# A change to a kernel

A Trainium2 kernel in raw Bass. Each change is traced through the code before it is run; then its result is given, and at the end why.

## The inputs

From the reference program:

~~~python
kernel_name = 'mk_gnn_preln_d2_gnn_r8_6061e9'
~~~

The reference program's inputs, by name, type and shape:

~~~text
x: float32 [6250, 128]
src: int32 [106250]
dst: int32 [106250]
edge_attr_16: float32 [106250, 16]
edge_attr_32: float32 [106250, 32]
L0_gnn_W_src: float32 [128, 128]
L0_gnn_b_src: float32 [128]
L0_gnn_W_dst: float32 [128, 128]
L0_gnn_b_dst: float32 [128]
L0_gnn_W_v: float32 [128, 128]
L0_gnn_b_v: float32 [128]
L1_gnn_W_node: float32 [128, 128]
L1_gnn_fc1: float32 [32, 128]
L1_gnn_b1: float32 [128]
L1_gnn_fc2: float32 [128, 128]
L1_gnn_b2: float32 [128]
L1_gnn_fc3: float32 [128, 128]
L1_gnn_b3: float32 [128]
L1_gnn_W_sh: float32 [16, 128]
L1_gnn_aW1: float32 [160, 128]
L1_gnn_ab1: float32 [128]
L1_gnn_aW2: float32 [128, 128]
L1_gnn_ab2: float32 [128]
L1_gnn_aW3: float32 [128, 8]
L1_gnn_ab3: float32 [8]
L1_gnn_W_out: float32 [128, 128]
~~~

## The kernel

This version passes the check below. Parts that the changes do not touch are left out, as marked.

~~~python
from contextlib import ExitStack
import concourse.bass as bass
from concourse import mybir
F32 = mybir.dt.float32
BF16 = mybir.dt.bfloat16
I32 = mybir.dt.int32
ALU = mybir.AluOpType
ACT = mybir.ActivationFunctionType
AX_X = mybir.AxisListType.X
RMAX = bass.bass_isa.ReduceOp.max
RADD = bass.bass_isa.ReduceOp.add
P = 128
N = 6250
E = 106250
C = 128
NB = -(-N // P)
NBT = NB + 1
NP = NBT * P
IT = 512
TJ = IT // P
NI = (E + NB * (IT - 1)) // IT
# ... lines 22 to 28 stand in the diff
SLOPE = 0.2
# ... lines 30 to 36 stand in the diff
assert NI % U == 0 and NBT % 2 == 0 and (OFF_MAX + IT) <= EP
def item(lap, u, d=0, turn=U):
    v = u + d
    return (lap + v // turn) * turn + v % turn, v % turn, lap + v // turn
def after(i, n):
    return not isinstance(i, int) or i >= n
def ring(s, lap):
    return s % R, lap * (U // R) + s // R
def exists(i, count):
    return not isinstance(i, int) or 0 <= i < count
def hold(eng, passed, *waits):
    for sem, n in waits:
        eng.wait_ge(sem, n)
        eng.sem_inc(passed, 1)
def run_items(eng, step, turns=LAPS, turn=U):
    for lap in (-1, 0):
# ... lines 53 to 57 left out
    for lap in (turns - 1, turns):
        for u in range(turn):
            step(lap, u)
def build(nc, x, src_pad, dst_pad, ea32, ea16, w0cat, b0cat, w1cat, fc1, b1, fc2, b2, fc3, b3, w_sh,
          aw1e, ab1, aw2, ab2, aw3, ab3, w_out, out):
    top = ExitStack()
    with top:
        def sb(name, shape, dt, stack=top):
            return stack.enter_context(nc.sbuf_tensor(name, shape, dt))
        def ps(name, shape, dt=F32, stack=top):
            return stack.enter_context(nc.psum_tensor(name, shape, dt))
        def sem(name, stack=top):
            return stack.enter_context(nc.semaphore(name))
        sp_passed = sem("sp_passed")
        pool_passed = sem("pool_passed")
# ... lines 73 to 80 stand in the diff
        dst_d = [dram(f"dst{l}_d", [NP, 3 * C], BF16) for l in range(2)]
        ea_d = dram("ea_d", [3 * EA, EP], BF16)
        sh_d = dram("sh_d", [3 * SH, EP], BF16)
        msg_d = dram("msg_d", [NI, P, TJ * C], F32)
        ident = sb("ident", [P, P], F32)
        iota_row = sb("iota_row", [P, P], F32)
# ... lines 87 to 92 stand in the diff
        big = sb("big", [P, NBT * 2 * C + NI * TJ * HEADS // 4], F32)
        acc0 = big[:, 0:NBT * 2 * C]
# ... lines 95 to 99 left out
        def norm_vector(eng, chain, source, to_act, from_act, stats, target, relu):
            def link(ins):
                chain[1] += 1
                ins.then_inc(chain[0], 1)
                eng.wait_ge(chain[0], chain[1])
# ... lines 105 to 112 left out
            nc.vector.tensor_scalar(var, var, 1.0 / C, EPS, ALU.mult, ALU.add).then_inc(to_act, 1)
# ... lines 114 to 123 left out
        def index_pass():
            st = ExitStack()
# ... lines 126 to 138 stand in the diff
                first = sb("first", [P, NBT], F32, st)
# ... lines 140 to 145 left out
                s_in = sem("ip_in", st)
                s_const = sem("ip_const", st)
                s_chain = sem("ip_chain", st)
                s_rows = sem("ip_rows", st)
# ... lines 150 to 152 left out
                s_out = sem("ip_out", st)
                s_items = sem("ip_items", st)
                s_back = sem("ip_back", st)
# ... lines 156 to 167 stand in the diff
                            sp.dma_start(base_d[g * P:(g + 1) * P].rearrange("(p k) -> p k", k=1),
                                         base[:, g:g + 1]).then_inc(s_items, 16)
                        sp.wait_ge(s_items, 64)
# ... lines 171 to 177 stand in the diff
                        pool.wait_ge(s_const, 1)
                        nc.gpsimd.affine_select(out=ident[:, :], in_=ident[:, :], compare_op=ALU.not_equal, fill=1.0,
# ... lines 180 to 192 left out
                    def _(dve):
                        chain = [0]
                        def link(ins):
# ... lines 196 to 211 stand in the diff
                            nc.vector.tensor_scalar(junk[:, :], here_f[:, :], float(P * b), 0.0, ALU.is_lt,
                                                    ALU.add, accum_out=count[:, b:b + 1]).then_inc(s_count, 1)
# ... lines 214 to 227 left out
                        for g in range(2):
# ... lines 229 to 236 left out
                            link(nc.vector.scalar_tensor_tensor(out=off, in0=me, scalar=float(IT), in1=off,
                                                                op0=ALU.mult, op1=ALU.add))
                            link(nc.vector.tensor_scalar(table[:, g, 0:1], off, float(OFF_MAX), None, ALU.min))
# ... lines 240 to 245 stand in the diff
            for a, d, k in ((ea32, ea_d, EA), (ea16, sh_d, SH)):
# ... lines 247 to 310 left out
        def node_tables(layer, w_dram, bias_dram):
            st = ExitStack()
            with st:
                pre = f"n{layer}_"
                wcat = sb(pre + "wcat", [P, 3 * C], F32, st)
                bias = sb(pre + "bias", [P, 3 * C], F32, st)
# ... lines 317 to 338 left out
                with nc.Block() as block:
# ... lines 340 to 348 left out
                        def step(lap, u):
                            i, s, _ = item(lap, u, 0, 2)
                            if not exists(i, NBT):
                                return
                            sp.wait_ge(s_row, i + 1)
                            sp.dma_start(rows_d[layer][bass.ds(i * P, P), :], row[:, s, 0:2 * C]).then_inc(s_store[s], 16)
                            sp.wait_ge(s_split, i + 1)
                            sp.dma_start(dst_d[layer][bass.ds(i * P, P), :], split[:, s, :]).then_inc(s_store[s], 16)
# ... lines 357 to 380 left out
                        def step(lap, u):
                            i, s, _ = item(lap, u, 0, 2)
                            if not exists(i, NBT):
                                return
                            if after(i, 2):
                                pool.wait_ge(s_tp, i - 1)
                            nc.gpsimd.tensor_copy(h_b[:, s, :], H[:, bass.ds(i, 1), :].rearrange("p n c -> p (n c)")).then_inc(s_hb, 1)
# ... lines 388 to 401 left out
                    def _(dve):
# ... lines 403 to 429 left out
                        def step(lap, u):
# ... lines 431 to 445 left out
                            nc.vector.tensor_tensor(rest[:, s, :], part, hi, ALU.subtract).then_inc(s_step, 1)
# ... lines 447 to 449 left out
                            nc.vector.tensor_tensor(lo, rest[:, s, :], mid, ALU.subtract).then_inc(s_split, 1)
                        run_items(dve, step, NBT // 2, 2)
        def layer0_edges():
            st = ExitStack()
            with st:
# ... lines 455 to 502 stand in the diff
                    @block.sync
                    def _(sp):
                        def indices(lap, u, d):
                            i, s, lp = item(lap, u, d)
                            if not exists(i, NI):
                                return
                            off = sp.value_load(items_row[0:1, bass.ds(i * 4, 1)], min_val=0, max_val=OFF_MAX)
                            g, gl = ring(s, lp)
                            if after(i, U):
                                hold(sp, sp_passed, (gat[g], 16 * TJ * (gl + 1 - U // R)))
                            sp.dma_start(sidx[s][:, :], src_pad[bass.ds(off, IT)].rearrange("(p j) -> p j", j=TJ)).then_inc(ldi[s], 16)
                        def rows(lap, u, d):
                            i, s, lp = item(lap, u, d)
# ... lines 516 to 518 left out
                            off = sp.value_load(items_row[0:1, bass.ds(i * 4, 1)], min_val=0, max_val=OFF_MAX)
                            row = sp.value_load(items_row[0:1, bass.ds(i * 4 + 1, 1)], min_val=0, max_val=NB * P)
# ... lines 521 to 555 stand in the diff
                                    out=G[:, g, j, :], out_offset=None, in_=rows_d[0][:, :],
# ... lines 557 to 563 stand in the diff
                        def front(lap, u, d):
                            i, s, lp = item(lap, u, d)
                            if not exists(i, NI):
                                return
# ... lines 568 to 574 stand in the diff
                            av = A[b][:, :].rearrange("p (e j) -> p j e", j=TJ)
                            for j in range(TJ):
                                nc.tensor.matmul(av[:, j, :], G[:, g, j, 0:C], ident[:, :], is_transpose=True,
                                                 start=(j == 0), stop=False, skip_group_check=True)
                            for k in range(3):
# ... lines 580 to 773 stand in the diff
                sidx = [sb(f"l1_sidx{k}", [P, TJ], I32, st) for k in range(U)]
                G = sb("l1_G", [P, R, TJ, 2 * C], F32, st)
                lo_t = sb("l1_lo", [P, R, IT], BF16, st)
# ... lines 777 to 779 left out
                oht = sb("l1_oht", [P, R, IT], BF16, st)
# ... lines 781 to 804 left out
                SC = ps("l1_SC", [P, TJ, C], F32, st)
                SP_ = ps("l1_SHP", [P, TJ, C], F32, st)
                LG = ps("l1_LG", [P, TJ, HEADS], F32, st)
# ... lines 808 to 832 left out
                with nc.Block() as block:
                    @block.sync
                    def _(sp):
# ... lines 836 to 853 left out
                        def indices(lap, u, d):
# ... lines 855 to 861 left out
                            sp.dma_start(sidx[s][:, :], src_pad[bass.ds(off, IT)].rearrange("(p j) -> p j", j=TJ)).then_inc(ldi[s], 16)
                        def rows(lap, u, d):
# ... lines 864 to 867 left out
                            off = sp.value_load(items_row[0:1, bass.ds(i * 4, 1)], min_val=0, max_val=OFF_MAX)
                            row = sp.value_load(items_row[0:1, bass.ds(i * 4 + 1, 1)], min_val=0, max_val=NB * P)
                            if after(i, R):
                                hold(sp, sp_passed,
# ... lines 872 to 878 stand in the diff
                                sp.dma_start(t[3 * n:4 * n, g, :], d[0:n, bass.ds(off, IT)]).then_inc(ld[g], 16)
                        def step(lap, u):
                            indices(lap, u, 4)
                            rows(lap, u, 0)
# ... lines 883 to 972 left out
                        def step(lap, u):
                            first(lap, u, 2)
                            second(lap, u, 1)
                            third(lap, u, 0)
# ... lines 977 to 1006 left out
                        def step(lap, u):
                            silu(lap, u, 2, h1p, h1s, h2p, h1_t, H1, 0)
                            silu(lap, u, 2, a1p, a1s, a2p, a1_t, A1, 1)
                            silu(lap, u, 1, h2p, h2s, sc_ready, h2_t, H2, 2)
                            silu(lap, u, 1, a2p, a2s, lg_ready, a2_t, A2, 3)
                            message(lap, u, -1)
                            keep(lap, u, -2)
# ... lines 1014 to 1017 left out
                    def _(dve):
                        done = 0
                        def link(ins):
                            nonlocal done
                            done += 1
                            ins.then_inc(s_cut, 1)
                            dve.wait_ge(s_cut, done)
# ... lines 1025 to 1035 left out
                        def onehot(lap, u, d):
                            i, s, lp = item(lap, u, d)
                            if not exists(i, NI):
                                return
                            g, gl = ring(s, lp)
# ... lines 1041 to 1047 stand in the diff
                            if not exists(i, NI):
                                return
                            b = s % 2
                            g, gl = ring(s, lp)
                            dve.wait_ge(gat[g], 16 * TJ * (gl + 1))
# ... lines 1053 to 1055 left out
                            nc.vector.tensor_tensor(pre_t[:, b, :, :], G[:, g, :, 0:C], SC[:, :, :], ALU.mult).then_inc(t_done, 1)
                            dve.wait_ge(t_done, i + 1)
                            dve.wait_ge(sh_ready, i + 1)
                            nc.vector.tensor_tensor(pre_t[:, b, :, :], pre_t[:, b, :, :], SP_[:, :, :], ALU.add).then_inc(pre_ready, 1)
# ... lines 1060 to 1063 left out
                        def step(lap, u):
                            onehot(lap, u, 3)
                            message(lap, u, 0)
# ... lines 1067 to 1139 left out
                        def link(ins):
                            chain[0] += 1
                            ins.then_inc(s_chain, 1)
                            dve.wait_ge(s_chain, chain[0])
# ... lines 1144 to 1184 left out
                        def step(lap, u):
                            weigh(lap, u, 1)
                            add(lap, u, 0)
# ... lines 1188 to 1237 left out
                        def step(lap, u):
                            i, s, _ = item(lap, u, 0, 2)
                            if not exists(i, NBT):
                                return
                            if after(i, 2):
                                pool.wait_ge(s_tp, i - 1)
                            nc.gpsimd.tensor_copy(a_b[:, s, :], acc1[:, bass.ds(i * C, C)]).then_inc(s_ab, 1)
# ... lines 1245 to 1259 left out
                        def step(lap, u):
                            i, s, _ = item(lap, u, 0, 2)
                            if not exists(i, NBT):
                                return
                            dve.wait_ge(s_pp, i + 1)
                            mine = H[:, bass.ds(i, 1), :].rearrange("p n c -> p (n c)")
                            nc.vector.tensor_tensor(mine, mine, pp[s][:, :], ALU.add).then_inc(s_sum, 1)
# ... lines 1267 to 1285 left out
    def pad(a, shape, at, fill=0):
# ... lines 1287 to 1292 left out
    dst_pad = pad(dst, (EP + 2,), (1,), NO_NODE)
    dst_pad[0] = -1
# ... lines 1295 to 1318 left out
~~~

## The check

Each version is built for the chip and then run in the instruction-level simulator with its race detector on. The run must end, and the outputs must be finite and agree with the reference within bounds. A version can fail by a data race, a semaphore race, a deadlock, NaN or inf, wrong values, a read of memory that it has not written, or a refusal by the build. The simulator fills memory that was never written with NaN and refuses most reads of bytes that still belong to an earlier tile. The race detector takes semaphore waits and drains, with what follows from them, as order. Queue order serves between TensorE's matmuls and transposes, except in the row-tile case below; on another engine it does not order a compute instruction's write after an earlier compute instruction's read, whatever the distance. It also counts as data races, when nothing orders them, two engines on one PSUM bank and 32-partition quadrant, reads included; two matmuls from different row tiles of one tiling mode into one bank and quadrant; and two Pool instructions in which different Q7 cores both read or both write the same 16 partitions, the cores being counted from each operand's start partition. A wait on an engine's compute instruction covers its earlier compute instructions. Most reads of SBUF or PSUM bytes last written under another tensor's name are refused, padding included.

## Change 1, to the kernel above

~~~diff
--- before.py
+++ after.py
@@ -22,7 +22,6 @@
 OFF_MAX = -(-E // IT) * IT
 EQ = -(-(OFF_MAX + IT) // P)
 EP = EQ * P
-SEL_DVE = 3
 HEADS = 8
 EA = 32
 SH = 16
@@ -30,7 +29,7 @@
 EPS = 1e-5
 FAR = -3.0e38
 NO_NODE = 8191
-OFF_RANGE = 16384.0
+CODE = (127 + 7) * P
 U = 8
 R = 4
 LAPS = NI // U
@@ -73,8 +72,7 @@
         def dram(name, shape, dt):
             return nc.dram_tensor(name, shape, dt).ap()
         pen_d = dram("pen_d", [EP], BF16)
-        low_d = dram("low_d", [EP], BF16)
-        pair_d = dram("pair_d", [EP, 2], F32)
+        code_d = dram("code_d", [EP], BF16)
         items_d = dram("items_d", [NI, 4], I32)
         base_d = dram("base_d", [NI], F32)
         rows_d = [dram(f"rows{l}_d", [NP, 2 * C], F32) for l in range(2)]
@@ -87,6 +85,8 @@
         iota_col = sb("iota_col", [P, 2], F32)
         items_row = sb("items_row", [1, NI * 4], I32)
         base_bc = sb("base_bc", [P, NI], F32)
+        mine_bc = sb("mine_bc", [P, NI], F32)
+        ident_b = sb("ident_b", [P, P], BF16)
         local = sb("local", [P, NI * TJ], F32)
         X = sb("X", [P, NBT, C], F32)
         H = sb("H", [P, NBT, C], F32)
@@ -126,13 +126,13 @@
             with st:
                 before = sb("before", [P, EQ], I32, st)
                 here = sb("here", [P, EQ], I32, st)
-                behind = sb("behind", [P, EQ], I32, st)
                 here_f = sb("here_f", [P, EQ], F32, st)
                 flag = sb("flag", [P, EQ], F32, st)
                 pen = sb("pen", [P, EQ], BF16, st)
-                low_i = sb("low_i", [P, EQ], I32, st)
-                low = sb("low", [P, EQ], BF16, st)
-                pair = sb("pair", [P, EQ, 2], F32, st)
+                code_i = sb("code_i", [P, EQ], I32, st)
+                code = sb("code", [P, EQ], BF16, st)
+                mine_f = sb("mine_f", [P, NI], F32, st)
+                mine_i = sb("mine_i", [P, NI], I32, st)
                 junk = sb("junk", [P, EQ], BF16, st)
                 count = sb("count", [P, NBT], F32, st)
                 ones = sb("ones", [P, P], F32, st)
@@ -156,12 +156,11 @@
                 with nc.Block() as block:
                     @block.sync
                     def _(sp):
-                        for k, t in enumerate((before, here, behind)):
+                        for k, t in enumerate((before, here)):
                             sp.dma_start(t[:, :], dst_pad[k:k + EP].rearrange("(p q) -> p q", q=EQ)).then_inc(s_in, 16)
-                        sp.wait_ge(s_rows, 3)
+                        sp.wait_ge(s_rows, 2)
                         sp.dma_start(pen_d.rearrange("(p q) -> p q", q=EQ), pen[:, :]).then_inc(s_out, 16)
-                        sp.dma_start(low_d.rearrange("(p q) -> p q", q=EQ), low[:, :]).then_inc(s_out, 16)
-                        sp.dma_start(pair_d.rearrange("(p q) k -> p q k", q=EQ), pair[:, :, :]).then_inc(s_out, 16)
+                        sp.dma_start(code_d.rearrange("(p q) -> p q", q=EQ), code[:, :]).then_inc(s_out, 16)
                         sp.wait_ge(s_table, 2)
                         for g in range(2):
                             sp.dma_start(items_d[g * P:(g + 1) * P, :], table[:, g, :]).then_inc(s_items, 16)
@@ -171,7 +170,7 @@
                         sp.dma_start(items_row[:, :], items_d.rearrange("(a i) k -> a (i k)", a=1)).then_inc(s_back, 16)
                         sp.dma_start(base_bc[:, :], base_d.partition_broadcast(P)).then_inc(s_back, 16)
                         sp.wait_ge(s_back, 32)
-                        sp.wait_ge(s_out, 48)
+                        sp.wait_ge(s_out, 32)
                     @block.gpsimd
                     def _(pool):
                         nc.gpsimd.memset(ident[:, :], 0.0).then_inc(s_const, 1)
@@ -196,16 +195,13 @@
                             chain[0] += 1
                             ins.then_inc(s_chain, 1)
                             dve.wait_ge(s_chain, chain[0])
-                        dve.wait_ge(s_in, 48)
+                        dve.wait_ge(s_in, 32)
                         link(nc.vector.tensor_tensor(flag[:, :], here[:, :], before[:, :], ALU.not_equal))
                         nc.vector.tensor_scalar(pen[:, :], flag[:, :], FAR, None, ALU.mult).then_inc(s_rows, 1)
-                        link(nc.vector.tensor_scalar(low_i[:, :], here[:, :], P - 1, None, ALU.bitwise_and))
-                        nc.vector.tensor_copy(low[:, :], low_i[:, :]).then_inc(s_rows, 1)
+                        link(nc.vector.tensor_scalar(code_i[:, :], here[:, :], float(CODE), None, ALU.add))
+                        link(nc.vector.tensor_scalar(code_i[:, :], code_i[:, :], 16, None, ALU.logical_shift_left))
+                        nc.vector.tensor_copy(code[:, :], code_i[:, :].bitcast(F32)).then_inc(s_rows, 1)
                         link(nc.vector.tensor_copy(here_f[:, :], here[:, :]))
-                        nc.vector.tensor_copy(pair[:, :, 0], here_f[:, :])
-                        link(nc.vector.tensor_tensor(flag[:, :], here[:, :], behind[:, :], ALU.is_equal))
-                        nc.vector.scalar_tensor_tensor(out=pair[:, :, 1], in0=flag[:, :], scalar=OFF_RANGE,
-                                                       in1=here_f[:, :], op0=ALU.mult, op1=ALU.add).then_inc(s_rows, 1)
                         for b in range(NBT):
                             if b:
                                 dve.wait_ge(s_count, b)
@@ -240,6 +236,13 @@
                             link(nc.vector.tensor_scalar(table[:, g, 1:2], nb, float(P), None, ALU.mult))
                             link(nc.vector.tensor_scalar(table[:, g, 2:3], nb, float(2 * C), None, ALU.mult))
                             nc.vector.tensor_scalar(base[:, g:g + 1], nb, float(P), None, ALU.mult).then_inc(s_table, 1)
+                        nc.vector.tensor_copy(ident_b[:, :], ident[:, :])
+                        dve.wait_ge(s_back, 32)
+                        link(nc.vector.tensor_scalar(mine_f[:, :], base_bc[:, :], iota_col[:, 0:1], float(CODE),
+                                                     ALU.add, ALU.add))
+                        link(nc.vector.tensor_copy(mine_i[:, :], mine_f[:, :]))
+                        link(nc.vector.tensor_scalar(mine_i[:, :], mine_i[:, :], 16, None, ALU.logical_shift_left))
+                        nc.vector.tensor_copy(mine_bc[:, :], mine_i[:, :].bitcast(F32))
         def split_attributes():
             cols = EP // (P // SH) // 8
             chunks = []
@@ -455,48 +458,42 @@
                 sidx = [sb(f"l0_sidx{k}", [P, TJ], I32, st) for k in range(U)]
                 G = sb("l0_G", [P, R, TJ, 2 * C], F32, st)
                 lo_t = sb("l0_lo", [P, R, IT], BF16, st)
-                pen_t = sb("l0_pen", [P, R, IT], BF16, st)
+                pen_t = sb("l0_pen", [P, R, IT + 2], BF16, st)
                 fd_t = sb("l0_fd", [P, R, 3 * C], BF16, st)
-                pair_t = sb("l0_pair", [P, R, TJ, 2], F32, st)
-                ends_t = sb("l0_ends", [P, U, TJ], F32, st)
+                dst_i = sb("l0_dst", [P, NI * TJ], I32, st)
                 oht = sb("l0_oht", [P, R, IT], BF16, st)
-                e_t = sb("l0_e", [P, R, IT + 1], F32, st)
+                e_t = sb("l0_e", [P, 2, IT], F32, st)
                 q_t = sb("l0_q", [P, 2, IT], F32, st)
-                w_t = sb("l0_w", [P, 2, IT], F32, st)
-                c_t = sb("l0_c", [P, 2, IT], F32, st)
-                wv_t = sb("l0_wv", [P, 2, IT], F32, st)
-                s_t = sb("l0_s", [P, 2, IT], F32, st)
-                r_t = sb("l0_r", [P, 2, IT], F32, st)
-                sel = sb("l0_sel", [P, 2, TJ, P], F32, st)
-                sr_e = sb("l0_sre", [P, 2, TJ, 2 * C], F32, st)
+                top_t = sb("l0_top", [P, 2, IT], F32, st)
+                w_t = sb("l0_w", [P, R, IT + 2], F32, st)
+                oh_e = sb("l0_ohe", [P, 2, TJ, P], F32, st)
+                we_t = sb("l0_we", [P, 2, TJ, 2 * C], F32, st)
+                rest_of = sb("l0_rest_of", [P, R], F32, st)
                 A = [ps(f"l0_A{k}", [P, IT], F32, st) for k in range(2)]
-                V = [ps(f"l0_V{k}", [P, IT], F32, st) for k in range(2)]
-                sr_p = [ps(f"l0_srp{k}", [P, 2, 2 * C], F32, st) for k in range(2)]
-                accp = ps("l0_accp", [P, 2 * C], F32, st)
+                W = [ps(f"l0_W{k}", [P, TJ, C], F32, st) for k in range(2)]
+                OH = ps("l0_OH", [P, TJ, P], F32, st)
+                accp = [ps(f"l0_accp{k}", [P, IT], F32, st) for k in range(2)]
                 ldi = [sem(f"l0_ldi{k}", st) for k in range(U)]
                 ld = [sem(f"l0_ld{k}", st) for k in range(R)]
                 gat = [sem(f"l0_gat{k}", st) for k in range(R)]
+                dst_here = sem("l0_dst_here", st)
                 oht_ready = sem("l0_oht_ready", st)
-                pairs_done = sem("l0_pairs_done", st)
                 a_ready = sem("l0_a_ready", st)
-                v_ready = sem("l0_v_ready", st)
                 a_copied = sem("l0_a_copied", st)
                 e_ready = sem("l0_e_ready", st)
-                carry_ready = sem("l0_carry_ready", st)
                 q_ready = sem("l0_q_ready", st)
+                top_ready = sem("l0_top_ready", st)
+                drop_ready = sem("l0_drop_ready", st)
                 gap_ready = sem("l0_gap_ready", st)
-                up_ready = sem("l0_up_ready", st)
-                down_ready = sem("l0_down_ready", st)
                 w_ready = sem("l0_w_ready", st)
-                c_ready = sem("l0_c_ready", st)
+                wt_ready = sem("l0_wt_ready", st)
+                oh_ready = sem("l0_oh_ready", st)
+                ohe_ready = sem("l0_ohe_ready", st)
+                rest_ready = sem("l0_rest_ready", st)
+                we_ready = sem("l0_we_ready", st)
                 wv_ready = sem("l0_wv_ready", st)
-                s_ready = sem("l0_s_ready", st)
-                r_ready = sem("l0_r_ready", st)
-                srt_ready = sem("l0_srt_ready", st)
-                sre_ready = sem("l0_sre_ready", st)
-                sel_pool = sem("l0_sel_pool", st)
-                sel_dve = sem("l0_sel_dve", st)
                 accp_ready = sem("l0_accp_ready", st)
+                acc_scaled = sem("l0_acc_scaled", st)
                 acc_done = sem("l0_acc_done", st)
                 zeroed = sem("l0_zeroed", st)
                 with nc.Block() as block:
@@ -521,35 +518,25 @@
                             if after(i, R):
                                 hold(sp, sp_passed,
                                      (a_ready, i - R + 1),
-                                     (gap_ready, i - R + 1),
-                                     (pairs_done, 2 * (i - R + 1)))
-                            sp.dma_start(lo_t[:, g, :], low_d[bass.ds(off, IT)].partition_broadcast(P)).then_inc(ld[g], 16)
-                            sp.dma_start(pen_t[:, g, :], pen_d[bass.ds(off, IT)].partition_broadcast(P)).then_inc(ld[g], 16)
+                                     (top_ready, i - R + 1))
+                            sp.dma_start(lo_t[:, g, :], code_d[bass.ds(off, IT)].partition_broadcast(P)).then_inc(ld[g], 16)
+                            sp.dma_start(pen_t[:, g, 0:IT], pen_d[bass.ds(off, IT)].partition_broadcast(P)).then_inc(ld[g], 16)
                             sp.dma_start(fd_t[:, g, :], dst_d[0][bass.ds(row, P), :]).then_inc(ld[g], 16)
-                            sp.dma_start(pair_t[:, g, :, :], pair_d[bass.ds(off, IT), :].rearrange("(p j) k -> p j k", j=TJ)).then_inc(ld[g], 16)
+                            sp.dma_start(dst_i[:, bass.ds(i * TJ, TJ)],
+                                         dst_pad[bass.ds(off + 1, IT)].rearrange("(p j) -> p j", j=TJ)).then_inc(dst_here, 16)
                         def step(lap, u):
                             indices(lap, u, 4)
                             rows(lap, u, 0)
                         run_items(sp, step)
                     @block.gpsimd
                     def _(pool):
-                        def select(lap, u, d):
-                            i, s, _ = item(lap, u, d)
-                            if not exists(i, NI):
-                                return
-                            hold(pool, pool_passed, (pairs_done, 2 * (i + 1)))
-                            if after(i, 2):
-                                hold(pool, pool_passed, (accp_ready, i - 1))
-                            for j in range(SEL_DVE, TJ):
-                                nc.gpsimd.tensor_scalar(sel[:, s % 2, j, :], iota_row[:, :], ends_t[:, s, j:j + 1], None,
-                                                        ALU.is_equal).then_inc(sel_pool, 1)
                         def gather(lap, u, d):
                             i, s, lp = item(lap, u, d)
                             if not exists(i, NI):
                                 return
                             g, _ = ring(s, lp)
                             if after(i, R):
-                                hold(pool, pool_passed, (v_ready, i - R + 1))
+                                hold(pool, pool_passed, (wv_ready, i - R + 1))
                             hold(pool, pool_passed, (ldi[s], 16 * (lp + 1)))
                             for j in range(TJ):
                                 nc.gpsimd.indirect_dma_start(
@@ -557,7 +544,6 @@
                                     in_offset=bass.IndirectOffsetOnAxis(ap=sidx[s][:, j:j + 1], axis=0)).then_inc(gat[g], 16)
                         def step(lap, u):
                             gather(lap, u, 4)
-                            select(lap, u, -1)
                         run_items(pool, step)
                     @block.tensor
                     def _(pe):
@@ -568,7 +554,7 @@
                             b = s % 2
                             g, gl = ring(s, lp)
                             pe.wait_ge(gat[g], 16 * TJ * (gl + 1))
-                            pe.wait_ge(ld[g], 64 * (gl + 1))
+                            pe.wait_ge(ld[g], 48 * (gl + 1))
                             pe.wait_ge(oht_ready, i + 1)
                             if after(i, 2):
                                 pe.wait_ge(a_copied, i - 1)
@@ -580,194 +566,204 @@
                                 last = nc.tensor.matmul(A[b][:, :], fd_t[:, g, k * C:(k + 1) * C], oht[:, g, :],
                                                         start=False, stop=(k == 2), skip_group_check=True)
                             last.then_inc(a_ready, 1)
-                        def values(lap, u, d):
-                            i, s, lp = item(lap, u, d)
-                            if not exists(i, NI):
-                                return
-                            g, gl = ring(s, lp)
-                            vv = V[s % 2][:, :].rearrange("p (e j) -> p j e", j=TJ)
-                            pe.wait_ge(gat[g], 16 * TJ * (gl + 1))
-                            if after(i, 2):
+                        def turn(lap, u, d):
+                            i, s, lp = item(lap, u, d)
+                            if not exists(i, NI):
+                                return
+                            b = s % 2
+                            g, _ = ring(s, lp)
+                            ov = oht[:, g, :].rearrange("p (e j) -> p j e", j=TJ)
+                            wv = w_t[:, g, 0:IT].rearrange("p (e j) -> p j e", j=TJ)
+                            if after(i, 1):
+                                pe.wait_ge(ohe_ready, i)
+                            for j in range(TJ):
+                                last = nc.tensor.matmul(OH[:, j, :], ov[:, j, :], ident_b[:, :],
+                                                        start=(j == 0), stop=(j == TJ - 1), skip_group_check=True)
+                            last.then_inc(oh_ready, 1)
+                            pe.wait_ge(w_ready, i + 1)
+                            if after(i, 2):
+                                pe.wait_ge(we_ready, i - 1)
                                 pe.wait_ge(wv_ready, i - 1)
                             for j in range(TJ):
-                                last = nc.tensor.matmul(vv[:, j, :], G[:, g, j, C:2 * C], ident[:, :], is_transpose=True,
+                                last = nc.tensor.matmul(W[b][:, j, :], wv[:, j, :], ident[:, :], is_transpose=True,
                                                         start=(j == 0), stop=(j == TJ - 1), skip_group_check=True)
-                            last.then_inc(v_ready, 1)
-                        def turn(lap, u, d):
-                            i, s, _ = item(lap, u, d)
-                            if not exists(i, NI):
-                                return
-                            b = s % 2
-                            pe.wait_ge(s_ready, i + 1)
-                            pe.wait_ge(r_ready, i + 1)
-                            if after(i, 1):
-                                pe.wait_ge(sre_ready, 2 * i)
+                            last.then_inc(wt_ready, 1)
+                        def collect(lap, u, d):
+                            i, s, lp = item(lap, u, d)
+                            if not exists(i, NI):
+                                return
+                            b = s % 2
+                            g, _ = ring(s, lp)
+                            pe.wait_ge(ohe_ready, i + 1)
+                            pe.wait_ge(we_ready, i + 1)
+                            pe.wait_ge(wv_ready, i + 1)
+                            if after(i, 2):
+                                pe.wait_ge(acc_done, i - 1)
+                            nc.tensor.matmul(accp[b][:, 2 * C:3 * C], w_t[:, g, IT:IT + 1].to_broadcast([P, P]), ident[:, :],
+                                             is_transpose=True, start=True, stop=True, skip_group_check=True)
                             for j in range(TJ):
-                                for k, t in enumerate((s_t, r_t)):
-                                    tv = t[:, b, :].rearrange("p (e j) -> p j e", j=TJ)
-                                    last = nc.tensor.matmul(sr_p[j // 2][:, j % 2, k * C:(k + 1) * C], tv[:, j, :],
-                                                            ident[:, :], is_transpose=True,
-                                                            start=(j % 2 == 0 and k == 0), stop=(j % 2 == 1 and k == 1),
-                                                            skip_group_check=True)
-                                if j % 2:
-                                    last.then_inc(srt_ready, 1)
-                        def collect(lap, u, d):
-                            i, s, _ = item(lap, u, d)
-                            if not exists(i, NI):
-                                return
-                            b = s % 2
-                            pe.wait_ge(sel_dve, i + 1)
-                            pe.wait_ge(sel_pool, (TJ - SEL_DVE) * (i + 1))
-                            pe.wait_ge(sre_ready, 2 * (i + 1))
-                            if after(i, 1):
-                                pe.wait_ge(acc_done, i)
-                            for j in range(TJ):
-                                last = nc.tensor.matmul(accp[:, :], sel[:, b, j, :], sr_e[:, b, j, :],
-                                                        start=(j == 0), stop=(j == TJ - 1))
+                                last = nc.tensor.matmul(accp[b][:, 0:2 * C], oh_e[:, b, j, :], we_t[:, b, j, :],
+                                                        start=(j == 0), stop=(j == TJ - 1), skip_group_check=True)
                             last.then_inc(accp_ready, 1)
                         def step(lap, u):
+                            turn(lap, u, 0)
+                            collect(lap, u, -1)
                             front(lap, u, 2)
-                            turn(lap, u, -1)
-                            collect(lap, u, -2)
-                            values(lap, u, 1)
                         run_items(pe, step)
                     @block.scalar
                     def _(act):
-                        act.wait_ge(zeroed, 5)
                         def bring(lap, u, d):
                             i, s, _ = item(lap, u, d)
                             if not exists(i, NI):
                                 return
                             act.wait_ge(a_ready, i + 1)
+                            if after(i, 2):
+                                act.wait_ge(gap_ready, i - 1)
+                            nc.scalar.activation(e_t[:, s % 2, :], A[s % 2][:, :], ACT.Copy).then_inc(a_copied, 1)
+                        def exps(lap, u, d):
+                            i, s, lp = item(lap, u, d)
+                            if not exists(i, NI):
+                                return
+                            g, _ = ring(s, lp)
+                            act.wait_ge(drop_ready, i + 1)
+                            act.wait_ge(gap_ready, i + 1)
+                            nc.scalar.activation(w_t[:, g, 0:IT + 1], w_t[:, g, 0:IT + 1], ACT.Exp).then_inc(w_ready, 1)
+                        def onehots(lap, u, d):
+                            i, s, lp = item(lap, u, d)
+                            if not exists(i, NI):
+                                return
+                            b = s % 2
+                            g, _ = ring(s, lp)
+                            act.wait_ge(oh_ready, i + 1)
+                            if after(i, 2):
+                                act.wait_ge(accp_ready, i - 1)
+                            nc.scalar.activation(oh_e[:, b, :, :], OH[:, :, :], ACT.Copy).then_inc(ohe_ready, 1)
                             if after(i, R):
-                                act.wait_ge(gap_ready, i - R + 2)
-                            nc.scalar.activation(e_t[:, s % R, 1:IT + 1], A[s % 2][:, :], ACT.Copy).then_inc(a_copied, 1)
-                        def exps(lap, u, d):
+                                act.wait_ge(acc_scaled, i - R + 1)
+                            nc.scalar.activation(rest_of[:, g:g + 1], oht[:, g, 0:1], ACT.Copy, scale=-1.0,
+                                                 bias=1.0).then_inc(rest_ready, 1)
+                        def weights(lap, u, d):
                             i, s, _ = item(lap, u, d)
                             if not exists(i, NI):
                                 return
                             b = s % 2
-                            act.wait_ge(gap_ready, i + 1)
-                            if after(i, 2):
-                                act.wait_ge(r_ready, i - 1)
-                                act.wait_ge(s_ready, i - 1)
-                            nc.scalar.activation(c_t[:, b, :], w_t[:, b, :], ACT.Relu).then_inc(up_ready, 1)
-                            act.wait_ge(up_ready, i + 1)
-                            nc.scalar.activation(w_t[:, b, :], w_t[:, b, :], ACT.Relu, scale=-1.0).then_inc(down_ready, 1)
-                            nc.scalar.activation(c_t[:, b, :], c_t[:, b, :], ACT.Exp, scale=-1.0).then_inc(c_ready, 1)
-                            act.wait_ge(down_ready, i + 1)
-                            nc.scalar.activation(w_t[:, b, :], w_t[:, b, :], ACT.Exp, scale=-1.0).then_inc(w_ready, 1)
-                        def evacuate(lap, u, d):
-                            i, s, _ = item(lap, u, d)
-                            if not exists(i, NI):
-                                return
-                            b = s % 2
+                            act.wait_ge(wt_ready, i + 1)
                             if after(i, 2):
                                 act.wait_ge(accp_ready, i - 1)
-                            for k in range(2):
-                                act.wait_ge(srt_ready, 2 * i + k + 1)
-                                nc.scalar.activation(sr_e[:, b, 2 * k:2 * k + 2, :], sr_p[k][:, :, :],
-                                                     ACT.Copy).then_inc(sre_ready, 1)
-                        def step(lap, u):
+                            nc.scalar.activation(we_t[:, b, :, 0:C], W[b][:, :, :], ACT.Copy).then_inc(we_ready, 1)
+                        def step(lap, u):
+                            exps(lap, u, 0)
+                            onehots(lap, u, 0)
+                            weights(lap, u, 0)
                             bring(lap, u, 2)
-                            evacuate(lap, u, -1)
-                            exps(lap, u, 1)
                         run_items(act, step)
                     @block.vector
                     def _(dve):
-                        for t in (acc0, e_t[:, :, :], q_t[:, :, :], s_t[:, :, :], r_t[:, :, :]):
+                        for t in (acc0, q_t[:, :, :], pen_t[:, :, IT:IT + 2]):
                             nc.vector.memset(t, 0.0).then_inc(zeroed, 1)
-                        dve.wait_ge(zeroed, 5)
+                        dve.wait_ge(zeroed, 3)
                         def onehot(lap, u, d):
                             i, s, lp = item(lap, u, d)
                             if not exists(i, NI):
                                 return
                             g, gl = ring(s, lp)
-                            dve.wait_ge(ld[g], 64 * (gl + 1))
+                            dve.wait_ge(ld[g], 48 * (gl + 1))
                             if after(i, R):
                                 dve.wait_ge(a_ready, i - R + 1)
-                            if after(i, U):
-                                dve.wait_ge(sel_pool, (TJ - SEL_DVE) * (i - U + 1))
-                                dve.wait_ge(sel_dve, i - U + 1)
-                            nc.vector.tensor_scalar(oht[:, g, :], lo_t[:, g, :], iota_col[:, 0:1], None,
+                                dve.wait_ge(oh_ready, i - R + 1)
+                                dve.wait_ge(rest_ready, i - R + 1)
+                            nc.vector.tensor_scalar(oht[:, g, :], lo_t[:, g, :], mine_bc[:, bass.ds(i, 1)], None,
                                                     ALU.is_equal).then_inc(oht_ready, 1)
-                            mine = base_bc[:, bass.ds(i, 1)].to_broadcast([P, TJ])
-                            nc.vector.tensor_tensor(local[:, bass.ds(i * TJ, TJ)], pair_t[:, g, :, 0], mine,
-                                                    ALU.subtract).then_inc(pairs_done, 1)
-                            nc.vector.tensor_tensor(ends_t[:, s, :], pair_t[:, g, :, 1], mine,
-                                                    ALU.subtract).then_inc(pairs_done, 1)
-                        def maximum(lap, u, d):
-                            i, s, lp = item(lap, u, d)
-                            if not exists(i, NI):
-                                return
-                            b = s % 2
-                            g, gl = ring(s, lp)
-                            e = e_t[:, g, 1:IT + 1]
+                        def leaky(lap, u, d):
+                            i, s, _ = item(lap, u, d)
+                            if not exists(i, NI):
+                                return
+                            e = e_t[:, s % 2, :]
                             dve.wait_ge(a_copied, i + 1)
                             nc.vector.scalar_tensor_tensor(out=e, in0=e, scalar=SLOPE, in1=e,
                                                            op0=ALU.mult, op1=ALU.max).then_inc(e_ready, 1)
-                            if after(i, 1):
-                                dve.wait_ge(gap_ready, i)
-                            nc.vector.tensor_copy(e_t[:, g, 0:1], e_t[:, (g - 1) % R, IT:IT + 1]).then_inc(carry_ready, 1)
-                            dve.wait_ge(ld[g], 64 * (gl + 1))
+                        def running(lap, u, d):
+                            i, s, lp = item(lap, u, d)
+                            if not exists(i, NI):
+                                return
+                            b = s % 2
+                            g, gl = ring(s, lp)
+                            dve.wait_ge(ld[g], 48 * (gl + 1))
                             dve.wait_ge(e_ready, i + 1)
-                            dve.wait_ge(carry_ready, i + 1)
-                            nc.vector.tensor_tensor_scan(q_t[:, b, :], e_t[:, g, 0:IT], pen_t[:, g, :],
-                                                         q_t[:, 1 - b, IT - 1:IT], ALU.max, ALU.add).then_inc(q_ready, 1)
+                            nc.vector.tensor_tensor_scan(q_t[:, b, :], pen_t[:, g, 0:IT], e_t[:, b, :],
+                                                         q_t[:, 1 - b, IT - 1:IT], ALU.add, ALU.max).then_inc(q_ready, 1)
+                        def back(lap, u, d):
+                            i, s, lp = item(lap, u, d)
+                            if not exists(i, NI):
+                                return
+                            b = s % 2
+                            g, _ = ring(s, lp)
                             dve.wait_ge(q_ready, i + 1)
-                            if after(i, 2):
-                                dve.wait_ge(s_ready, i - 1)
-                                dve.wait_ge(wv_ready, i - 1)
-                            nc.vector.tensor_tensor(w_t[:, b, :], e, q_t[:, b, :], ALU.subtract).then_inc(gap_ready, 1)
-                        def sums(lap, u, d):
-                            i, s, _ = item(lap, u, d)
-                            if not exists(i, NI):
-                                return
-                            b = s % 2
-                            dve.wait_ge(w_ready, i + 1)
-                            dve.wait_ge(v_ready, i + 1)
-                            if after(i, 2):
-                                dve.wait_ge(r_ready, i - 1)
-                            nc.vector.tensor_tensor(wv_t[:, b, :], w_t[:, b, :], V[b][:, :], ALU.mult).then_inc(wv_ready, 1)
-                            dve.wait_ge(c_ready, i + 1)
-                            if after(i, 2):
-                                dve.wait_ge(srt_ready, 2 * (i - 1))
-                            if after(i, 1):
-                                dve.wait_ge(s_ready, i)
-                                dve.wait_ge(r_ready, i)
-                            nc.vector.tensor_tensor_scan(s_t[:, b, :], c_t[:, b, :], w_t[:, b, :],
-                                                         s_t[:, 1 - b, IT - 1:IT], ALU.mult, ALU.add).then_inc(s_ready, 1)
-                            dve.wait_ge(wv_ready, i + 1)
-                            nc.vector.tensor_tensor_scan(r_t[:, b, :], c_t[:, b, :], wv_t[:, b, :],
-                                                         r_t[:, 1 - b, IT - 1:IT], ALU.mult, ALU.add).then_inc(r_ready, 1)
-                        def select(lap, u, d):
-                            i, s, _ = item(lap, u, d)
-                            if not exists(i, NI):
-                                return
-                            dve.wait_ge(pairs_done, 2 * (i + 1))
+                            nc.vector.tensor_tensor_scan(top_t[:, b, ::-1], pen_t[:, g, IT:0:-1], q_t[:, b, ::-1],
+                                                         FAR, ALU.add, ALU.max).then_inc(top_ready, 1)
+                        def gap(lap, u, d):
+                            i, s, lp = item(lap, u, d)
+                            if not exists(i, NI):
+                                return
+                            b = s % 2
+                            g, _ = ring(s, lp)
+                            dve.wait_ge(top_ready, i + 1)
+                            if after(i, R):
+                                dve.wait_ge(accp_ready, i - R + 1)
+                            nc.vector.tensor_scalar(w_t[:, g, IT:IT + 1], q_t[:, 1 - b, IT - 1:IT], top_t[:, b, 0:1], 0.0,
+                                                    ALU.subtract, ALU.min).then_inc(drop_ready, 1)
+                            nc.vector.tensor_tensor(w_t[:, g, 0:IT], e_t[:, b, :], top_t[:, b, :],
+                                                    ALU.subtract).then_inc(gap_ready, 1)
+                        def weigh(lap, u, d):
+                            i, s, lp = item(lap, u, d)
+                            if not exists(i, NI):
+                                return
+                            b = s % 2
+                            g, gl = ring(s, lp)
+                            dve.wait_ge(gat[g], 16 * TJ * (gl + 1))
+                            dve.wait_ge(wt_ready, i + 1)
                             if after(i, 2):
                                 dve.wait_ge(accp_ready, i - 1)
-                            nc.vector.tensor_tensor(sel[:, s % 2, 0:SEL_DVE, :],
-                                                    iota_row[:, :].unsqueeze(1).to_broadcast([P, SEL_DVE, P]),
-                                                    ends_t[:, s, 0:SEL_DVE].unsqueeze(2).to_broadcast([P, SEL_DVE, P]),
-                                                    ALU.is_equal).then_inc(sel_dve, 1)
-                        def add(lap, u, d):
-                            i, s, _ = item(lap, u, d)
-                            if not exists(i, NI):
-                                return
+                            nc.vector.tensor_tensor(we_t[:, b, :, C:2 * C], W[b][:, :, :], G[:, g, :, C:2 * C],
+                                                    ALU.mult).then_inc(wv_ready, 1)
+                        def scale(lap, u, d):
+                            i, s, lp = item(lap, u, d)
+                            if not exists(i, NI):
+                                return None
+                            b = s % 2
+                            g, _ = ring(s, lp)
                             at = dve.value_load(items_row[0:1, bass.ds(i * 4 + 2, 1)], min_val=0, max_val=NB * 2 * C)
+                            mine = acc0[:, bass.ds(at, 2 * C)]
+                            dve.wait_ge(rest_ready, i + 1)
                             dve.wait_ge(accp_ready, i + 1)
                             if after(i, 1):
                                 dve.wait_ge(acc_done, i)
-                            mine = acc0[:, bass.ds(at, 2 * C)]
-                            nc.vector.tensor_tensor(mine, mine, accp[:, :], ALU.add).then_inc(acc_done, 1)
-                        def step(lap, u):
+                            both = mine.rearrange("p (k c) -> p k c", k=2)
+                            nc.vector.scalar_tensor_tensor(out=both,
+                                                           in0=accp[b][:, 2 * C:3 * C].unsqueeze(1).to_broadcast([P, 2, C]),
+                                                           scalar=rest_of[:, g:g + 1], in1=both,
+                                                           op0=ALU.max, op1=ALU.mult).then_inc(acc_scaled, 1)
+                            return mine
+                        def add(lap, u, d, mine):
+                            i, s, _ = item(lap, u, d)
+                            if not exists(i, NI):
+                                return
+                            dve.wait_ge(acc_scaled, i + 1)
+                            nc.vector.tensor_tensor(mine, mine, accp[s % 2][:, 0:2 * C], ALU.add).then_inc(acc_done, 1)
+                        def step(lap, u):
+                            leaky(lap, u, 1)
+                            mine = scale(lap, u, -2)
+                            running(lap, u, 1)
+                            add(lap, u, -2, mine)
+                            back(lap, u, 1)
+                            weigh(lap, u, 0)
+                            gap(lap, u, 1)
                             onehot(lap, u, 3)
-                            maximum(lap, u, 1)
-                            sums(lap, u, 0)
-                            select(lap, u, -1)
-                            add(lap, u, -3)
                         run_items(dve, step)
+                        dve.wait_ge(dst_here, 16 * NI)
+                        nc.vector.tensor_tensor(local[:, :].rearrange("p (i j) -> p i j", j=TJ),
+                                                dst_i[:, :].rearrange("p (i j) -> p i j", j=TJ),
+                                                base_bc[:, :].unsqueeze(2).to_broadcast([P, NI, TJ]), ALU.subtract)
         def layer1_edges():
             st = ExitStack()
             with st:
@@ -872,7 +868,7 @@
                                      (a1p, i - R + 1),
                                      (h1p, i - R + 1),
                                      (sh_ready, i - R + 1))
-                            sp.dma_start(lo_t[:, g, :], low_d[bass.ds(off, IT)].partition_broadcast(P)).then_inc(ld[g], 16)
+                            sp.dma_start(lo_t[:, g, :], code_d[bass.ds(off, IT)].partition_broadcast(P)).then_inc(ld[g], 16)
                             sp.dma_start(pd_t[:, g, :], dst_d[1][bass.ds(row, P), :]).then_inc(ld[g], 16)
                             for t, d, n in ((ea_t, ea_d, EA), (sh_t, sh_d, SH)):
                                 sp.dma_start(t[0:3 * n, g, :], d[:, bass.ds(off, IT)]).then_inc(ld[g], 16)
@@ -1041,7 +1037,7 @@
                             dve.wait_ge(ld[g], 96 * (gl + 1))
                             if after(i, R):
                                 dve.wait_ge(a1p, i - R + 1)
-                            nc.vector.tensor_scalar(oht[:, g, :], lo_t[:, g, :], iota_col[:, 0:1], None,
+                            nc.vector.tensor_scalar(oht[:, g, :], lo_t[:, g, :], mine_bc[:, bass.ds(i, 1)], None,
                                                     ALU.is_equal).then_inc(oht_ready, 1)
                         def message(lap, u, d):
                             i, s, lp = item(lap, u, d)
~~~

### Trace

1. Hunks in order.
 - Constants: SEL_DVE and OFF_RANGE go; CODE = 134*128 = 17152.
 - DRAM: low_d and pair_d become code_d.
 - New permanent tiles mine_bc and ident_b.
 - index_pass: tiles behind, low and pair go; code, code_i, mine_f and mine_i arrive; s_in drops to 32, s_rows to 2, s_out to 32.
 - End of index_pass: ident_b and mine_bc are written.
 - layer0: new tiles, PSUM A×2, W×2, OH, accp×2, and a new semaphore set.
 - SP loads three tiles per ring slot (48) plus dst_i.
 - Pool loses select.
 - PE: front, turn, collect. ACT: bring, exps, onehots, weights. DVE: leaky, running, back, gap, weigh, scale, add, onehot.
 - layer1: lo_t comes from code_d, compared with mine_bc.

2. Index counts. Two loads give s_in 32. s_rows gets one from pen and one from code, so 2. Two stores give s_out 32. All match.

3. Codes. The largest is 17152 + 8191 = 25343 = 0x62FF. Shifted by 16 it is a positive finite fp32 whose low half is zero, so the bf16 copy is exact. mine is base + p + 17152, treated the same way. The fp32 add stays below 2^24. Node 8191 lies outside 6272..6399, so padding matches no partition, even for spare items. Each step in the chain is linked, and mine_bc is written after `dve.wait_ge(s_back, 32)`. An item that spills into the next block now gets a zero one-hot column for those edges, which is what the new sums need.

4. Space. NI = 256. Permanent tiles come to about 122 KB and layer 0 to about 69 KB (G 16384, w_t 8224, we_t 8192, eight tiles near 4 KB, fd_t 3072, and small ones), about 191 KB against 208 KiB. PSUM: 2 + 2 + 1 + 2 = 7 banks of 8, each tile one whole bank.

5. The mathematics. `running` computes q = max(q_prev + pen, e), with pen = FAR at a segment start. `back` runs backward with pen shifted by one, pen_t[IT] being the memset 0, so top is the segment's maximum up to the end of the item. For item 0, dst_pad[0] = -1 gives FAR first, and q_t is zeroed. w = exp(e - top) is at most 1. The drop is clamped at 0 by `ALU.min`. rest_of is 0 only for the first edge's node, so max(exp(drop), rest) scales only that node. No infinity arises: state is always maxed with a finite value, and FAR + 0 stays finite.

6. PE shapes. OH[e, j, n] = the sum of ov[p, e] * ident_b[p, n], a transpose of the one-hot. The broadcast transpose places exp(drop[c]) in accp[b][:, 2C:3C] on every partition. The following `start=(j == 0)` clears the bank's bits but not its data, as the Trainium skill's PSUM page states, so that data stays readable. Those columns are not accumulated into.

7. Do the waits close a circle? Take t = 10. PE turn(10) needs w_ready 11, from exps(10), from gap(10), which is in DVE's step 9. DVE leaky(11) needs bring(11), in ACT's step 9, which needs front(11), in PE's step 9. scale(8) needs collect(8), in PE's step 9, which needs weigh(8), in DVE's step 8. weigh(10) needs turn(10). onehot(13) needs turn(9) and rest 9. gather(14) needs weigh(10). No circle appears. In the first steps the `after` guards drop the waits on missing items, and the last steps end with `exists`.

8. Same-engine write after read on DVE. running(11) writes q_t[1], which gap(10) read as the other slot. `dve.wait_ge(e_ready, i + 1)` waits for leaky(11), queued after gap(10), so it covers that read. back(11) writes top_t[1] after q_ready 12, which covers gap(9). add(8) follows acc_scaled 9. scale(8) follows acc_done 8. The e_t slot is released to ACT by gap_ready i-1. These are ordered.

9. SBUF rings across engines. lo_t is released by a_ready, whose front followed oht_ready. pen_t is released by top_ready. oht is released by a_ready, oh_ready and rest_ready. w_t is released by accp_ready i-3, since collect reads its last column and followed turn. oh_e and we_t are released by accp_ready i-1. G is released by wv_ready, and front's read of G precedes that through the chain a_ready, a_copied, e_ready. All hold.

10. PSUM banks by engine.
 - A[b]: PE writes it, then ACT reads it after a_ready, and PE rewrites it after a_copied.
 - OH: PE, then ACT, then PE after ohe_ready.
 - accp[b]: PE, then DVE scale and add, then PE after acc_done.
 - W[b] has two readers. ACT weights: `act.wait_ge(wt_ready, i + 1)` and accp_ready i-1, then `activation(we_t[:, b, :, 0:C], W[b][:, :, :], ACT.Copy)`. DVE weigh: gat, `dve.wait_ge(wt_ready, i + 1)` and accp_ready i-1, then `tensor_tensor(we_t[:, b, :, C:2 * C], W[b][:, :, :], G..., ALU.mult)`.

11. Is there an indirect order between those two reads? Take i = 10, b = 0. Before weigh(10), DVE waited for a_copied 12 (bring(11), issued in ACT's step 9, before weights(10)), rest_ready 9, and its own completions. None covers weights(10), issued in ACT's step 10. In the other direction, before weights(10) ACT waited for drop_ready and gap_ready 11 (gap(10), DVE's step 9), oh_ready 11, acc_scaled 7 and wt_ready 11. None covers weigh(10). we_ready and wv_ready meet only in PE, in collect(10) and turn(12). So both engines may read bank W[0], all four quadrants, after the same wt_ready 11. The Trainium skill's PSUM page counts a ScalarE read with a VectorE read on one bank and quadrant as a collision, and the check counts reads too. The same pair recurs for every item from 0 to 255.

12. Remaining places. The DVE writes to ident_b and mine_bc end index_pass, and their readers are in later blocks. The ordering of `ident` before the ident_b copy rests on lines left out. weigh has one PSUM input, and scale has one. The reversed slices need a negative step; the Vector engine page names step ±1 as a condition of its 2×_1P mode, and the Trainium skill shows no slice with a negative step.

13. Weighing. The values and the waits for progress hold. The one fault is the unordered pair of reads of W[b] by ACT and DVE, released by the same semaphore, present on every schedule and first met at item 0. Refusal of a reversed slice is a smaller possibility. The forecast is a data race by PSUM bank conflict.

Verdict before the run: it fails with a data race (chance of passing: 5 in 100).

### Result

The version failed with a data race.

~~~text
PsumBankConflict: PSUM bank conflict (core 0): Activation READ(l0_W0) and the earlier DVE READ(l0_W0) both use PSUM bank 2, partitions 0-31, and nothing orders them: the earlier instruction is DVE instruction #414 and engine Activation is only synchronized with DVE instructions through #409.
Prior Instruction I-4007 : DVE TensorTensor wait:S[l0_wt_ready]>=1 out=[dt.float32@l0_we_set+128:[[2048, 128], [256, 4], [1, 128]]] in=[dt.float32@l0_W0_set:[[512, 128], [1, 512]], dt.float32@l0_G_set+128:[[4096, 128], [256, 4], [1, 128]]] op=AluOpType.mult  update:S[l0_wv_ready]++1
Current Instruction I-3620 : ACT Activation wait:S[l0_wt_ready]>=1 out=[dt.float32@l0_we_set:[[2048, 128], [256, 4], [1, 128]]] in=[dt.float32@l0_W0_set:[[512, 128], [1, 512]], 0, 1, 0] func=ActivationFunctionType.Copy  update:S[l0_we_ready]++1
~~~

## Trying a fix

Step 11 found this fault: DVE I-4007 (#414, weigh) and ACT I-3620 (weights) both read l0_W0 after l0_wt_ready>=1, while Activation knows DVE only through #409. Making weigh wait for weights through we_ready orders both W banks.

~~~diff
--- before.py
+++ after.py
@@ -723,4 +723,5 @@
                             dve.wait_ge(gat[g], 16 * TJ * (gl + 1))
                             dve.wait_ge(wt_ready, i + 1)
+                            dve.wait_ge(we_ready, i + 1)
                             if after(i, 2):
                                 dve.wait_ge(accp_ready, i - 1)
~~~

weigh(i) now follows weights(i), and turn(i + 2) already waits for both reads before it rewrites the bank. No circle arises: weights(i) follows exps(i), which needs gap(i) from the preceding DVE step, and its accp_ready and acc_scaled counts concern older items. The remaining risk is a second fault after the first item, such as the read of the scale columns in accp, or an ordering that rests on left-out lines. Chance of passing: 82 in 100.

The patched version passed the check.

The run confirms that one DVE wait orders the two reads; the patched version was not run on a chip. The patch cures the fault: `weigh` of an item now starts only after `weights` of the same item, and so also after the `exps` and `onehots` that stand before it in ACT's queue. The older `wt_ready` wait in `weigh` is now implied, since `weights` waits for it first. A wait by `weights` for `wv_ready` is the other printed place; no run tested it. No other PSUM tile of layer 0 has two reading engines.

## Why change 1 failed

The deciding rule is in the check's text (two engines on one bank and quadrant, reads included) and in the PSUM page, which agree. Before the change each PSUM tile of layer 0 had one reading engine: ACT for `A` and `sr_p`, DVE for `V` and `accp`.

The results on a chip could be harmed: the PSUM page measures a ScalarE read against a VectorE read as `PSUM_COLLISION`, status 1004 and mostly wrong data when they overlap. Whether these two overlap in time on a chip was not tested.

The trace in hindsight. Step 11 decided it, and step 10 had set the two reads side by side. Recounted: `NI` = 256, about 122 KB permanent plus 68,800 bytes for layer 0, seven PSUM banks, and the item numbers of steps 7, 8 and 11. Step 12's doubt about `ident` rests on left-out lines. Its doubt about reversed slices is settled: the failing version was built and ran, and the patched version keeps those lines. The trace named no second certain fault, and the run of the patched version showed none.

To carry over. When a change lets ScalarE and VectorE both access one PSUM bank in the same 32-partition quadrant, reads included, check that waits or drains, direct or through a third engine, put one access after the completion of the other. A shared producer semaphore alone orders neither read after the other.
